# A change to a kernel

A Trainium2 kernel in raw Bass. Each change is traced through the code before it is run; then its result is given, and at the end why.

## The inputs

From the reference program:

~~~python
kernel_name = 'mk_gnn_preln_d2_gnn_r8_d6ea26'
~~~

The reference program's inputs, by name, type and shape:

~~~text
x: float32 [12500, 96]
src: int32 [400000]
dst: int32 [400000]
edge_attr_32: float32 [400000, 32]
edge_weight: float32 [400000]
L0_gnn_mW1: float32 [128, 96]
L0_gnn_mb1: float32 [96]
L0_gnn_mW2: float32 [96, 96]
L0_gnn_mb2: float32 [96]
L0_gnn_gW1: float32 [128, 96]
L0_gnn_gb1: float32 [96]
L0_gnn_gW2: float32 [96, 1]
L0_gnn_gb2: float32 [1]
L0_gnn_uW1: float32 [192, 96]
L0_gnn_ub1: float32 [96]
L0_gnn_uW2: float32 [96, 96]
L0_gnn_ub2: float32 [96]
L0_gnn_ln_g: float32 [96]
L0_gnn_ln_b: float32 [96]
L1_gnn_W0: float32 [96, 96]
L1_gnn_b0: float32 [96]
L1_gnn_W1: float32 [96, 96]
L1_gnn_b1: float32 [96]
L1_gnn_Wr0: float32 [96, 96]
L1_gnn_br0: float32 [96]
L1_gnn_Wr1: float32 [96, 96]
L1_gnn_br1: float32 [96]
~~~

## The kernel

This version passes the check below. Parts that the changes do not touch are left out, as marked.

~~~python
import contextlib
import concourse.bass as bass
import concourse.mybir as mybir
from concourse.alu_op_type import AluOpType as ALU
F32 = mybir.dt.float32
I32 = mybir.dt.int32
BF16 = mybir.dt.bfloat16
F16 = mybir.dt.float16
ACT = mybir.ActivationFunctionType
AX = mybir.AxisListType
N = 12500
E = 400000
D = 96
ED = 32
P = 128
EPS = 1e-5
TILES_PER_CHUNK = 7
CHUNK = P * TILES_PER_CHUNK
CHUNKS = -(-N // CHUNK)
NODES = CHUNKS * CHUNK
CF = TILES_PER_CHUNK * D
QUAD = 4
GROUP = 8
QUADS_PER_ITER = 4
GROUPS_PER_ITER = 2
TILES_PER_ITER = QUAD * QUADS_PER_ITER
ITERS = -(-E // (P * TILES_PER_ITER))
QUADS = ITERS * QUADS_PER_ITER
GROUPS = ITERS * GROUPS_PER_ITER
TILES = ITERS * TILES_PER_ITER
# ... lines 31 to 44 stand in the diff
PAD_TILES = (EDGES - E) // P
PAD_GROUPS = -(-(EDGES - E) // (P * GROUP))
QUAD_SPARED = [min(QUAD - 1, max(0, PAD_TILES - QUAD * s)) for s in range(QUADS_PER_ITER)]
GROUP_SPARED = [min(GROUP - 1, max(0, PAD_TILES - GROUP * b)) for b in range(GROUPS_PER_ITER)]
# ... lines 49 to 53 left out
WIDTH = 20
# ... lines 55 to 60 left out
OCTETS = SIDE_TILES // OCTET
# ... lines 62 to 64 left out
STEP_TILES = max(STEP_SIZE) * GROUP
UNIT_STEPS = 4
UNIT_GROUPS = UNIT_STEPS // 2 * PAIR_GROUPS
MAIN_GROUPS = MAIN_TILES // GROUP
# ... lines 69 to 76 left out
BANK_BLOCKS = (24, 25, 24, 25)
BANK_FIRST = (0, 24, 49, 73)
# ... lines 79 to 81 left out
BANK_Z = tuple(b * FAN + (b >= HALF_BLOCKS) for b in BANK_FIRST)
# ... lines 83 to 98 left out
PASSES = 2 * (N // WINDOW + 1)
# ... lines 100 to 107 left out
BUILD_FROM = ITERS - OCTETS
OCTET_PAIRS = OCTETS // 2
SLICES = BUILD_FROM
SLICE = SIDE_TILES // SLICES
ALL_PREP = 35
UPD_ROWS = D + 3
def after(engine, semaphore, value):
    if not (isinstance(value, int) and value <= 0):
        engine.wait_ge(semaphore, value)
class Steps:
    def __init__(self, engine, semaphore, base):
        self.engine, self.semaphore, self.base, self.n = engine, semaphore, base, 0
    def did(self, instruction):
        self.n += 1
        return instruction.then_inc(self.semaphore, 1)
    def wait(self):
        self.engine.wait_ge(self.semaphore, self.base + self.n)
# ... lines 125 to 135 left out
def build(nc, io):
    ctx = contextlib.ExitStack()
    with ctx:
# ... lines 139 to 146 left out
        def sb_in(phase, name, shape, dt=F32):
            return phase.enter_context(nc.sbuf_tensor(name, shape, dt))
# ... lines 149 to 153 left out
        mix_scale = [dram(f"mix_scale{l}", [D, NODES]) for l in range(2)]
        mix_add = [dram(f"mix_add{l}", [D, NODES]) for l in range(2)]
        feat_src = dram("feat_src", [D, NODES])
        adjacency = [dram(f"adjacency{i}", [HALF_PIECES, P, OCTETS, PIECE_Z]) for i in range(2)]
        feat_keep = [dram(f"feat_keep{l}", [D, NODES]) for l in range(2)]
# ... lines 159 to 162 left out
        acc = sb("acc", [P, ACC])
        with contextlib.ExitStack() as edges_phase:
            rel = sb_in(edges_phase, "rel", [P, TILES])
            weight = sb_in(edges_phase, "weight", [P, TILES])
            attr = [sb_in(edges_phase, f"attr{b}", [P, 2 * P]) for b in range(GROUPS_PER_ITER)]
            w_attr = sb_in(edges_phase, "w_attr", [P, QUAD * H2])
            lim_g = sb_in(edges_phase, "lim_g", [GB, 8, 4])
            diag = sb_in(edges_phase, "diag", [GB, 5, GB])
# ... lines 171 to 176 stand in the diff
            w_src = sb_in(source_phase, "w_src", [D + 1, H2])
            centring = sb_in(source_phase, "centring", [D, D])
        with contextlib.ExitStack() as edges_phase:
            prod = sb_in(edges_phase, "prod", [P, QUAD, D])
            msg = [sb_in(edges_phase, f"msg{b}", [P, QUAD, ACC_ROWS]) for b in range(2)]
            hot = [sb_in(edges_phase, f"hot{b}", [P, QUAD, WINDOW]) for b in range(2)]
        with contextlib.ExitStack() as conv_phase:
            hot_own = [sb_in(conv_phase, f"conv_hot{b}", [P, GROUP * WINDOW]) for b in range(2)]
            feat_half = sb_in(conv_phase, "feat_half", [D, HALF])
        work_end = sb("work_end", [P, 1752])
        with contextlib.ExitStack() as conv_phase:
            ring = [sb_in(conv_phase, f"ring{i}", [P, UNIT_OCTETS, PIECE_Z]) for i in range(RING)]
            rows_more = sb_in(conv_phase, "rows_more", [P, GROUP * D])
            hot_more = sb_in(conv_phase, "hot_more", [P, GROUP * WINDOW])
        with contextlib.ExitStack() as edges_phase:
            side_res = sb_in(edges_phase, "side_res", [P, 5, SIDE_TILES], BF16)
            side_z = sb_in(edges_phase, "side_z", [P, SIDE_TILES], F16)
            with contextlib.ExitStack() as prep_phase:
                never = sb_in(prep_phase, "never", [P, MASKED])
                prep_i = [sb_in(prep_phase, f"prep_i{i}", [P, SLICE], I32) for i in range(3)]
                prep = [sb_in(prep_phase, f"prep{i}", [P, SLICE]) for i in range(13)]
                prep_rel = sb_in(prep_phase, "prep_rel", [P, SLICE])
            blocks = [sb_in(edges_phase, f"blocks{h}", [P, BLOCKS, OCTET_FANS]) for h in range(2)]
            y_first = [sb_in(edges_phase, f"one_hot_src0{t}", [P, 3, P], BF16) for t in range(QUAD)]
            z_s = [[None] + [sb_in(edges_phase, f"one_hot_dst{q}{t}", [P, 2 * Z_PAD], BF16) for t in range(1, QUAD)]
# ... lines 202 to 221 left out
        base_f = sb("base_f", [P, GROUPS])
        base_i = sb("base_i", [1, GROUPS], I32)
        first_base = sb("first_base", [P, GROUPS])
# ... lines 225 to 227 left out
        pass_f = sb("pass_f", [P, PASSES])
# ... lines 229 to 238 left out
        zero = sb("zero", [P, 1])
# ... lines 240 to 276 left out
        src_ids = [sb(f"src_ids{b}", [P, GROUP], I32) for b in range(GROUPS_PER_ITER)]
        hid = [hid_all[:, QUAD * H2 * s:QUAD * H2 * (s + 1)].rearrange("p (t f) -> p t f", f=H2)
               for s in range(QUADS_PER_ITER)]
        logit = [b[:, CF:CF + QUAD] for b in buf_h]
        gate_t = [b[:, CF + QUAD:CF + 2 * QUAD] for b in buf_h]
        count_i = hid_all[:, QUAD * H2 * 3:QUAD * H2 * 3 + 2 * Z_PAD].bitcast(I32)
        rows_own = [hid_all[:, GROUP * D * b:GROUP * D * (b + 1)] for b in range(3)]
        rows_of = [[rows_own[0], rows_own[1]],
                   [feat_space[0][:, 0:GROUP * D], feat_space[1][:, 0:GROUP * D], rows_own[2], rows_more[:, :]]]
        hots_of = [[hot_own[0][:, :], x_c[0][:, 0:GROUP * WINDOW]],
                   [hot_own[1][:, :], buf_h[1][:, 0:GROUP * WINDOW], buf_b[1][:, 0:GROUP * WINDOW], hot_more[:, :]]]
        conv_g = [[t.rearrange("p (t f) -> p t f", f=D) for t in step] for step in rows_of]
        conv_s = [[t.rearrange("p (t w) -> p t w", w=WINDOW) for t in step] for step in hots_of]
        streams = hid_all[:, 3 * GROUP * D:]
        conv_ids = [streams[:, STEP_TILES * j:STEP_TILES * (j + 1)].bitcast(I32) for j in range(2)]
        conv_rel = [streams[:, STEP_TILES * j:STEP_TILES * (j + 1)] for j in range(2, 4)]
        conv_wt = [streams[:, STEP_TILES * j:STEP_TILES * (j + 1)] for j in range(4, 6)]
        side_base = streams[0:1, 6 * STEP_TILES:6 * STEP_TILES + UNIT_QUADS].bitcast(I32)
# ... lines 295 to 297 left out
        dst_i = dst_f.bitcast(I32)
        lim = setup_edges[:, TILES:TILES + 2 * GROUPS].rearrange("p (m g) -> p m g", m=2)
        span = sb("span", [GB, 2])
        top = sb("top", [P, 2])
        top_i = sb("top_i", [P, 2], I32)
        pa = ps("pa", 1024)
        pb = ps("pb", 1024)
        sg = [ps("sg0", 512), ps("sg1", 512)]
# ... lines 306 to 312 stand in the diff
        gate_ps, own_ps = pa[0:D, 0:HALF], pa[0:D, 512:512 + HALF]
        side_ps = [px[0:D, 0:FANS], const[0:D, 0:FANS]]
        side_all_ps = px[:, 4 * D:4 * D + P]
# ... lines 316 to 334 left out
        s_ids = [sem(f"ids_in{b}") for b in range(GROUPS_PER_ITER)]
        s_attr = [sem(f"attr_in{b}") for b in range(GROUPS_PER_ITER)]
        s_gath = [sem(f"gathered{s}") for s in range(QUADS_PER_ITER)]
# ... lines 338 to 340 left out
        s_prod = sem("gate_products")
        s_dotted = sem("gate_logits")
        s_tanh = sem("tanh_done")
        s_gcol = sem("gate_columns")
        s_gated = sem("gated")
        s_seg = sem("segment_sums")
        s_acc = sem("accumulated")
        s_shift = sem("windows_moved")
# ... lines 349 to 388 left out
        tb = [{k: sem(f"table{l}_{k}") for k in ("mm", "scaled", "out")} for l in range(2)]
        cv = [{k: sem(f"conv{l}_{k}") for k in
# ... lines 391 to 398 left out
        cb = [{k: sem(f"comb{l}_{k}") for k in ("in0", "in1", "steps", "kept")} for l in range(2)]
# ... lines 400 to 438 left out
        def over_chunks(eng, body, begin=0):
            for c in range(begin, 2):
                body(c, c, 0)
            with eng.Fori(1, CHUNKS // 2 - 1) as pair:
                c = eng.snap(pair * 2)
# ... lines 444 to 447 left out
        def is_at(c, *chunks):
            return isinstance(c, int) and c in chunks
# ... lines 450 to 457 left out
        def wait_apart(eng, semaphore, value):
            eng.wait_ge(semaphore, value)
            if not isinstance(value, int):
                eng.sem_inc(s_passed, 1)
        def load_rounds(eng):
            return eng.value_load(rounds_i[0:1, 0:1], min_val=1, max_val=N // WINDOW + 1)
        def gathered(it, unit, spared):
            return it * (16 * unit) + 16 * (unit - spared)
        def gathers_back(pool, semaphores, counts, s_round):
            pool.inc_swdge_sem(semaphores, counts, mode="sub").then_inc(s_round, 1)
        def edge_pass(eng, rounds, iteration, round_end=None, part=None, round_start=None, alone=0, end=None):
            with eng.Fori(0, rounds) as r:
# ... lines 470 to 480 stand in the diff
                    for h in range(2):
                        o = eng.snap(w * 2 + h) if not isinstance(w, int) else w * 2 + h
# ... lines 483 to 495 stand in the diff
                    pair(w, False)
                pair(OCTET_PAIRS - 1, True)
                if round_end:
                    round_end(r)
        def load_passes(eng):
            eng.wait_ge(s_passes, 1)
            return eng.value_load(passes_i[0:1, 0:1], min_val=1, max_val=PASSES)
# ... lines 503 to 506 left out
        def rows_gathered(m, j, slot):
            return m * (16 * GROUP) + 16 * (GROUP - CONV_SPARED[group_of(j, slot)])
        def table_chunk(c, k=0, m=TILES_PER_CHUNK):
            return table_sb[:, bass.ds(c * CF + D * k, D * m)]
        def half_chunk(t, h):
            return t[:, bass.ds(h * HALF, HALF)]
        def whole_chunk(t, c):
            return t[:, bass.ds(c * CHUNK, CHUNK)]
        def transposes(src):
            for k in range(TILES_PER_CHUNK):
                last = nc.tensor.transpose(pa[0:D, 512 * (k // 4) + P * (k % 4):512 * (k // 4) + P * (k % 4 + 1)],
                                           src[:, k * D:(k + 1) * D], ident[:, :])
            return last
        @block.sync
        def _(sp):
# ... lines 522 to 536 left out
            rounds = load_rounds(sp)
# ... lines 538 to 552 left out
            def store_blocks(o, nb, h, i):
                if i == 0:
                    wait_apart(sp, s_evac, nb * PARTS + (PARTS + EVAC_CREDIT))
# ... lines 556 to 562 stand in the diff
                            wait_apart(sp, s_gath[s], gathered(it - 1, QUAD, QUAD_SPARED[s]))
                    sp.dma_start(src_ids[b][:, :], chunk(io["src"], it * 2 + b)).then_inc(s_ids[b], 16)
                    if not first:
                        sp.wait_ge(s_attr_mm, QUADS_PER_ITER * (n - 1) + 2 * b + 2)
                    sp.dma_start(attr[b][:, :], chunk(io["attr"], it * 2 + b)).then_inc(s_attr[b], 16)
                    if build:
                        o, nb, h, _ = build
                        if not (isinstance(o, int) and o < 2):
                            store_blocks(o - 2, nb - 2, h, b)
            def load_side_edges(c, done):
                cols = bass.ds(MAIN_TILES + c * SLICE, SLICE)
                sp.dma_start(prep_i[0][:, :], io["src_side"][:, bass.ds(c * SLICE, SLICE)]).then_inc(s_prep_in, 16)
                sp.dma_start(prep_i[1][:, :], io["dst"][:, cols]).then_inc(s_prep_in, 16)
                sp.dma_start(prep_i[2][:, :], io["dst"][0:1, cols].partition_broadcast(P)).then_inc(s_prep_in, 16)
            def keep_side_rel(c, done):
                wait_apart(sp, s_prep, done * ALL_PREP + ALL_PREP)
                sp.dma_start(rel_keep[:, bass.ds(MAIN_TILES + MASKED + c * SLICE, SLICE)],
# ... lines 580 to 582 left out
            def edges_end(r):
                o0 = sp.snap(r * OCTETS)
                for h in range(2):
                    for i in range(2):
                        store_blocks(OCTETS - 2 + h, o0 + (OCTETS - 2 + h), h, i)
# ... lines 588 to 629 left out
            for l in range(2):
# ... lines 631 to 634 left out
                def load_edges(j, k, late, u=0):
                    tile0, width = GROUP * group_of(k, 0, u), GROUP * STEP_SIZE[j]
                    sp.dma_start(conv_rel[j][:, 0:width],
                                 rel_keep[:, bass.ds(late * MAIN_TILES + tile0, width)]).then_inc(s_conv_edges[j], 16)
                    sp.dma_start(conv_wt[j][:, 0:width],
                                 io["weight"][:, bass.ds(late * SIDE_TILES + tile0, width)]).then_inc(s_conv_edges[j], 16)
# ... lines 641 to 646 left out
                def load_base(u, s=cv[l]):
                    sp.dma_start(side_base, io["side_base"][0:1, bass.ds(u * UNIT_QUADS, UNIT_QUADS)]).then_inc(s["base"], 16)
                def load_mix_half(h, s=mx, l=l):
                    sp.dma_start(feat_half[:, :], half_chunk(feat_keep[l], h)).then_inc(s["in"], 16)
                    sp.dma_start(dinv_c, dinv_halves[bass.ds(h, 1), :].partition_broadcast(D)).then_inc(s["in"], 16)
# ... lines 652 to 673 left out
                sp.sem_inc(cv[l]["acc"], ACC_CREDIT)
# ... lines 675 to 735 left out
        def _(pool):
            do = Steps(pool, s_pool_const, 0)
            for fill in (lambda: pool.memset(w_attr[:, :], 0.0),
# ... lines 739 to 742 left out
                         lambda: pool.iota(count_i, pattern=[[1, 2 * Z_PAD]], base=0, channel_multiplier=0),
                         lambda: pool.memset(h_t[0][D:D + 1, :], 1.0),
                         lambda: pool.memset(h_t[1][D:D + 1, :], 1.0),
                         lambda: pool.memset(hid[0][:, :, :], 0.0),
                         lambda: pool.memset(hid[1][:, :, :], 0.0),
                         lambda: pool.memset(hid[2][:, :, :], 0.0),
                         lambda: pool.memset(zero[:, :], 0.0),
                         lambda: pool.memset(neg_half[:, :], -0.5)):
                do.did(fill())
                do.wait()
            pool.memset(acc[:, :], 0.0).then_inc(s_acc0[0], 1)
            pool.wait_ge(s_acc0[0], 1)
            def inverse_root(i, out):
# ... lines 756 to 764 left out
            rounds = load_rounds(pool)
            for p in range(2):
                pool.wait_ge(s_h_out[p], 16 * (CHUNKS // 2))
                pool.wait_ge(s_feat_src[p], 16 * (CHUNKS // 2))
            pool.memset(never[:, :], NEVER).then_inc(s_never, 1)
# ... lines 770 to 776 stand in the diff
                    if not first:
                        wait_apart(pool, s_gated, QUADS_PER_ITER * (n - 1) + s + 1)
                    for t in range(QUAD_SPARED[s] if first else 0, QUAD):
                        j = QUAD * (s % 2) + t
                        pool.indirect_dma_start(
                            out=hid[s][:, t, :], out_offset=None, in_=src_rows,
# ... lines 783 to 789 stand in the diff
            def x_plus_b(c, p, pair):
                pool.wait_ge(s_up_in[p], 32 * pair + 32)
                pool.tensor_tensor(tiles(x_c[p][:, :]), tiles(x_c[p][:, :]), per_feature(ln_b[:, :]),
                                   ALU.add).then_inc(s_x_b, 1)
            def update(c, p, pair):
# ... lines 795 to 799 left out
                pool.tensor_copy(columns(acc, c, D), zero[0:D, :].to_broadcast([D, CHUNK])).then_inc(s_acc0[1], 1)
# ... lines 801 to 808 left out
            for l in range(2):
# ... lines 810 to 812 left out
                def gather_group(n, j, slot, spared, s=cv[l], l=l):
                    wait_apart(pool, s["seg"], n + (SEG_CREDIT - PAIR_GROUPS + 1))
                    for t in range(spared, GROUP):
                        col = GROUP * slot + t
                        pool.indirect_dma_start(
                            out=conv_g[j][slot][:, t, :], out_offset=None, in_=conv_rows[l],
                            in_offset=bass.IndirectOffsetOnAxis(ap=conv_ids[j][:, col:col + 1], axis=0),
# ... lines 820 to 828 left out
                with pool.Fori(0, passes) as p:
# ... lines 830 to 834 left out
                    wait_apart(pool, cv[l]["acc"], n0 + (MAIN_GROUPS + ACC_CREDIT))
# ... lines 836 to 838 left out
                if l == 0:
                    wait_apart(pool, s_round[1], passes + 1)
                    pool.sem_inc(s_round[2], 1)
                    with pool.Fori(0, CHUNKS) as c:
                        pool.wait_ge(cb[0]["steps"], COMB_STEPS * c + COMB_READ)
                        pool.tensor_copy(columns(acc, c, D), zero[0:D, :].to_broadcast([D, CHUNK])).then_inc(s_acc0[2], 1)
        @block.tensor
        def _(pe):
            pe.wait_ge(s_pool_const, POOL_CONSTANTS)
# ... lines 848 to 851 left out
            for m, bank in ((0, pa), (1, pb)):
                for q in range(4):
                    last = nc.tensor.transpose(bank[0:GB, P * q:P * (q + 1)],
                                               lim[:, m, GB * q:GB * (q + 1)], ident[:, :])
            last.then_inc(s_setup_pe, 1)
            pe.wait_ge(s_setup, 14)
            nc.tensor.matmul(sg[0][:, 0:GB], ones[0:GB, :], diag[:, 4, :], start=True, stop=True)
            for q in range(4):
                last = nc.tensor.matmul(sg[1][:, GB * q:GB * (q + 1)], ones[0:GB, :], diag[:, q, :],
                                        start=True, stop=True)
            last.then_inc(s_setup_pe, 1)
            pe.wait_ge(s_ready, 1)
            def products(c, p):
                pe.wait_ge(s_src_ht, 4 * c + 2)
                banks = [(table_slot, k, m, D + 1, w_src) for _, k, m in TABLE_SLOTS]
                banks += [(lambda k: node_slot(table_ps, k), k, m, D, centring) for k, m in NODE_SLOTS]
                for i, (slot, k0, m, rows, w) in enumerate(banks):
                    after(pe, s_src_ev, SRC_COPIES * (c - 1) + i + 1)
                    for k in range(k0, k0 + m):
                        last = nc.tensor.matmul(slot(k), tile_cols(h_t[p], k, rows), w[:, :], start=True, stop=True)
                    last.then_inc(s_src_mm, 1)
            def source(c, p, pair):
                pe.wait_ge(s_src_h, c + 1)
                after(pe, s_src_ht, 4 * c)
# ... lines 876 to 880 left out
            rounds = load_rounds(pe)
            pe.wait_ge(s_src_ev, SRC_COPIES * CHUNKS)
            def attr_product(n, s, free):
                if s % 2 == 0:
                    pe.wait_ge(s_attr[s // 2], 16 * n + 16)
                if free:
                    pe.wait_ge(s_added, QUADS_PER_ITER * n + s - 1)
                for h in range(2):
                    last = nc.tensor.matmul(
                        attr_ps[s % 2][:, 512 * h:512 * h + 2 * H2], attr[s // 2][:, P * (s % 2):P * (s % 2 + 1)],
                        w_attr[:, 2 * H2 * h:2 * H2 * (h + 1)], start=True, stop=True)
                last.then_inc(s_attr_mm, 1)
            def bank_free(i):
# ... lines 894 to 899 stand in the diff
                    side_off[0:1, :], engines=[mybir.EngineType.PE], min_val=0, max_val=LAST_PLACE,
                    skip_runtime_bounds_check_because="DVE has bounded them")
                return [(0, *places[0:QUAD - 1]), (0, *places[QUAD - 1:])]
            def build_part(i, nb, places):
# ... lines 904 to 907 left out
                m, first, z0 = BANK_BLOCKS[b], BANK_FIRST[b], BANK_Z[b]
                flat = part_bank[i % BANKS][:, 0:WIDTH * m]
                out = flat.rearrange("p (b w) -> p b w", w=WIDTH)
                wide = z_wide[q][:, WIDTH * first:WIDTH * (first + m)]
# ... lines 912 to 915 left out
                for t in range(1, QUAD):
                    for k in range(3):
                        op = nc.tensor.matmul(out[:, :, bass.ds(places[q][t], FAN)], y_s[q][t][:, k, :],
# ... lines 919 to 925 stand in the diff
                if first:
                    for s in range(3):
                        attr_product(n, s, s == 2)
                for s in range(QUADS_PER_ITER):
                    if s + 3 < QUADS_PER_ITER:
                        attr_product(n, s + 3, True)
                    elif not last:
                        attr_product(n + 1, s + 3 - QUADS_PER_ITER, True)
# ... lines 934 to 950 stand in the diff
                pe.wait_ge(s_feat_in[p], 16 * pair + 16)
                for i in range(2):
                    out = pb[0:D, 512 * i:512 * i + HALF]
                    nc.tensor.matmul(out, upd_top[:, :], feat_in[p][:, HALF * i:HALF * (i + 1)], start=True, stop=False)
                    last = nc.tensor.matmul(out, msg_upd[:, :], half_columns(acc, c, i, D + 1), start=False, stop=True)
                last.then_inc(s_up_u, 1)
            def new_h(c, p):
                pe.wait_ge(s_up_h, c + 1)
                after(pe, s_up_ht, 4 * c)
                transposes(q_c[p]).then_inc(s_up_t, 1)
            def table_rows(c, p, l):
                after(pe, tb[l]["scaled"], 2 * (c - l))
                for k in range(TILES_PER_CHUNK):
                    nodes = tile_cols(h_t[p], k, D) if l == 0 else node_cols(h_t[p], k, D)
                    last = nc.tensor.matmul(node_slot(rows_ps(l, p), k), nodes, conv_w[l][:, 0:D], start=True, stop=True)
                last.then_inc(tb[l]["mm"], 1)
            def update(c, p, pair):
# ... lines 968 to 970 left out
                for k in range(TILES_PER_CHUNK):
                    last = nc.tensor.matmul(node_slot(sg, k, D + 1), node_cols(u_t, k, UPD_ROWS), upd_w2[:, :],
                                            start=True, stop=True)
                last.then_inc(s_up_mm, 1)
# ... lines 975 to 989 left out
            for l in range(2):
                pe.wait_ge(tb[l]["scaled"], 2 * CHUNKS)
                def segment(k, j, m, slot, n0, u=0, s=cv[l]):
                    if slot == 0 and k >= 2:
                        pe.wait_ge(s["acc"], n0 + group_of(k - 1, ACC_CREDIT, u))
# ... lines 995 to 1042 left out
                def combine(c, p, pair, l=l):
# ... lines 1044 to 1046 left out
                    else:
                        pe.wait_ge(cb[1]["steps"], COMB_STEPS * c + COMB_STEPS)
                        after(pe, s_final, 2 * (c - 1))
                        for k in range(TILES_PER_CHUNK):
                            last = nc.tensor.transpose(node_slot(out_ps[p], k), node_cols(h_t[p], k, D), ident[0:D, 0:D])
                        last.then_inc(s_out_t, 1)
                over_chunks(pe, combine)
        @block.scalar
        def _(act):
            act.wait_ge(s_pool_const, POOL_CONSTANTS)
# ... lines 1057 to 1080 left out
            def source(c, p, pair):
                act.wait_ge(s_src_t, c + 1)
                after(act, s_src_mm, SRC_COPIES * (c - 1))
# ... lines 1084 to 1086 left out
            act.wait_ge(s_setup, SETUP_STEPS)
# ... lines 1088 to 1090 left out
            rounds = load_rounds(act)
            def gelu(n, s):
                act.wait_ge(s_added, QUADS_PER_ITER * n + s + 1)
                flat = hid[s][:, :, :].rearrange("p t f -> p (t f)")
                nc.scalar.activation(flat, flat, ACT.Gelu).then_inc(s_gelu, 1)
            def tanh(n, s, free):
                act.wait_ge(s_dotted, QUADS_PER_ITER * n + s + 1)
                if free:
                    act.wait_ge(s_gated, QUADS_PER_ITER * n + s - 1)
                nc.scalar.activation(gate_t[s % 2][:, :], logit[s % 2][:, :], ACT.Tanh,
                                     bias=gate_b2_half[:, 0:1], scale=0.5).then_inc(s_tanh, 1)
            def weigh(n, s):
                act.wait_ge(s_gcol, QUADS_PER_ITER * n + s + 1)
                m = msg[s % 2]
# ... lines 1105 to 1107 left out
            def keep_part(i, nb, h, w):
# ... lines 1109 to 1111 left out
                act.wait_ge(s_built, nb * PARTS + (i + 1 + BUILT_CREDIT))
                m, first = BANK_BLOCKS[b], BANK_FIRST[b]
                nc.scalar.activation(
# ... lines 1115 to 1121 stand in the diff
                    tanh(n, 0, False)
                for s in range(QUADS_PER_ITER):
                    weigh(n, s)
                    if build:
                        keep_part(2 * s, *build[1:])
                    if s + 1 < QUADS_PER_ITER:
                        tanh(n, s + 1, not (first and s == 0))
                    elif not last:
                        tanh(n + 1, 0, True)
                    if s + 2 < QUADS_PER_ITER:
                        gelu(n, s + 2)
                    elif not last:
                        gelu(n + 1, s + 2 - QUADS_PER_ITER)
                    if build:
                        keep_part(2 * s + 1, *build[1:])
# ... lines 1137 to 1143 left out
            act.wait_ge(s_never, 1)
            act.dma_start(rel_keep[:, MAIN_TILES:MAIN_TILES + MASKED], never[:, :]).then_inc(s_rel_out, 16)
            def prepared(c, done):
# ... lines 1147 to 1153 stand in the diff
                after(act, s_up_mm, c)
                for i in range(2):
                    nc.scalar.activation(u_t[0:D, HALF * i:HALF * (i + 1)], pb[0:D, 512 * i:512 * i + HALF],
                                         ACT.Gelu, bias=upd_b1[:, 0:1]).then_inc(s_up_g, 1)
                nc.scalar.activation(u_t[GATE_ROW:ACC_ROWS, :], acc[GATE_ROW:ACC_ROWS, bass.ds(c * CHUNK, CHUNK)],
                                     ACT.Copy).then_inc(s_up_g, 1)
            def new_h(c, p, pair):
                act.wait_ge(s_up_t, c + 1)
                after(act, tb[0]["mm"], c - 1)
# ... lines 1163 to 1179 left out
            for l in range(2):
                act.wait_ge(tb[l]["scaled"], 2 * CHUNKS)
                if l == 0:
                    for h in range(2):
                        act.wait_ge(s_block_out[h], rounds * (32 * OCTET_PAIRS) + 32)
# ... lines 1185 to 1234 left out
        def _(dve):
# ... lines 1236 to 1266 left out
            do = Steps(dve, s_setup, 0)
# ... lines 1268 to 1270 left out
            by_group = rel[:, :].rearrange("p (g t) -> p g t", t=GROUP)
            do.did(v.tensor_reduce(lim[:, 0, :], by_group, AX.X, ALU.min))
            do.did(v.tensor_reduce(lim[:, 1, :], by_group, AX.X, ALU.max))
            padded = rel[:, 0:PAD_GROUPS * GROUP]
            masked = dst_f[:, 0:PAD_GROUPS * GROUP]
            do.did(v.scalar_tensor_tensor(out=masked, in0=padded, scalar=float(N), in1=padded,
                                          op0=ALU.is_lt, op1=ALU.mult))
            do.wait()
            do.did(v.tensor_reduce(lim[:, 1, 0:PAD_GROUPS], masked.rearrange("p (g t) -> p g t", t=GROUP),
                                   AX.X, ALU.max))
            source(0, 0, 0)
            dve.wait_ge(s_setup_pe, 2)
            do.did(v.tensor_reduce(lim_g[:, 0, :], pa[0:GB, 0:512].rearrange("g (q p) -> g q p", p=P), AX.X, ALU.min))
            do.did(v.tensor_reduce(lim_g[:, 1, :], pb[0:GB, 0:512].rearrange("g (q p) -> g q p", p=P), AX.X, ALU.max))
            do.wait()
            do.did(v.tensor_tensor(lim_g[:, 2, :], lim_g[:, 1, :], lim_g[:, 0, :], ALU.subtract))
            do.wait()
            do.did(v.tensor_reduce(span[:, 0:1], lim_g[:, 2, :], AX.X, ALU.max))
            dve.wait_ge(s_pool_const, POOL_CONSTANTS)
            for q in range(4):
                do.did(v.tensor_scalar(diag[:, q, :], ident[0:GB, 0:GB], lim_g[:, 0, q:q + 1], None, ALU.mult))
            do.wait()
            do.did(v.tensor_scalar(diag[:, 4, :], ident[0:GB, 0:GB], span[:, 0:1], None, ALU.mult))
            dve.wait_ge(s_setup_pe, 3)
# ... lines 1295 to 1301 stand in the diff
            do.did(v.tensor_scalar(top_i[:, 1:2], top_i[:, 0:1], WINDOW_LOG2, None, ALU.arith_shift_right))
            do.wait()
            do.did(v.tensor_scalar(rounds_i[:, :], top_i[:, 1:2], 1, None, ALU.add))
            do.did(v.tensor_scalar(centring[:, :], ident[0:D, 0:D], -1.0 / D, None, ALU.add))
            dve.wait_ge(s_weights, 16 * WEIGHT_LOADS)
            do.wait()
            assert do.n == SETUP_STEPS
# ... lines 1309 to 1321 stand in the diff
                if flag is not None:
                    do.did(v.tensor_scalar(side_flag[:, :], flag, 0.0, None, ALU.is_equal))
                do.wait()
                do.did(v.tensor_copy(base_i[:, :], base_f[0:1, :]))
                do.wait()
            do = Steps(dve, s_counts, 0)
            do.did(v.tensor_copy(iota_f[:, :], count_i[:, 0:WINDOW]))
            do.did(v.tensor_copy(iota_lo[:, :], count_i[:, 0:P]))
            do.did(v.tensor_scalar(pass_f[:, :], count_i[:, 0:PASSES], float(WINDOW), None, ALU.mult))
# ... lines 1331 to 1333 left out
            for i0 in range(0, WIDE_Z, 2 * Z_PAD):
                i1 = min(i0 + 2 * Z_PAD, WIDE_Z)
                do.did(v.tensor_scalar(iota_wide[:, i0:i1], count_i[:, 0:i1 - i0], float(i0), None, ALU.add))
# ... lines 1337 to 1339 left out
            rounds = load_rounds(dve)
            v.tensor_tensor(by_group, by_group, first_base[:, :].unsqueeze(2).to_broadcast([P, GROUPS, GROUP]),
                            ALU.subtract).then_inc(s_window, 1)
            dve.wait_ge(s_window, 1)
            v.tensor_reduce(w2_mean[:, 0:1], upd_w2[:, 0:D], AX.X, ALU.add).then_inc(s_w2, 1)
# ... lines 1345 to 1347 left out
            v.tensor_tensor(upd_w2[:, 0:D], upd_w2[:, 0:D], w2_mean[:, 1:2].to_broadcast([UPD_ROWS, D]),
# ... lines 1349 to 1351 left out
            def dst_quad(it, s):
                return rel[:, bass.ds(it * TILES_PER_ITER + QUAD * s, QUAD)].unsqueeze(2).to_broadcast([P, QUAD, WINDOW])
            def add(it, n, s):
                i = QUADS_PER_ITER * n + s
                dve.wait_ge(s_gath[s], gathered(it, QUAD, QUAD_SPARED[s]))
# ... lines 1357 to 1360 left out
            def dot(n, s, first):
# ... lines 1362 to 1365 left out
                v.tensor_tensor(prod[:, :, :], hid[s][:, :, D:H2],
                                gate_w2_now.unsqueeze(1).to_broadcast([P, QUAD, D]), ALU.mult).then_inc(s_prod, 1)
                dve.wait_ge(s_prod, i + 1)
                v.tensor_reduce(logit[s % 2][:, :], prod[:, :, :], AX.X, ALU.add).then_inc(s_dotted, 1)
            def gate(it, n, s, free):
                i = QUADS_PER_ITER * n + s
                m = msg[s % 2]
                if free:
                    dve.wait_ge(s_seg, i - 1)
                v.tensor_tensor(hot[s % 2][:, :, :], iota.unsqueeze(1).to_broadcast([P, QUAD, WINDOW]),
                                dst_quad(it, s), ALU.is_equal)
                v.tensor_copy(m[:, :, DEG_ROW], weight[:, bass.ds(it * TILES_PER_ITER + QUAD * s, QUAD)])
                dve.wait_ge(s_tanh, i + 1)
                v.tensor_scalar(m[:, :, GATE_ROW], gate_t[s % 2][:, :], 0.5, 0.5, ALU.mult, ALU.add).then_inc(s_gcol, 1)
            def pick_sides(o, nb):
                cols = bass.ds(o * OCTET, OCTET)
# ... lines 1382 to 1386 left out
            def spread_sides(q, t0, nb):
# ... lines 1388 to 1391 left out
                for t in (t0, t0 + 1):
# ... lines 1393 to 1395 left out
                    else:
                        v.tensor_scalar(z_s[q][t][:, :], iota_z[:, :], place, None, ALU.is_equal)
                    v.scalar_tensor_tensor(out=y_s[q][t][:, :, :], in0=iota_lo[:, :].unsqueeze(1).to_broadcast([P, 3, P]),
# ... lines 1399 to 1407 stand in the diff
                    dot(n, 0, True)
                for s in range(QUADS_PER_ITER):
# ... lines 1410 to 1419 stand in the diff
                        spread_sides(0, 2 * (s - 2), ahead[1])
                    if s + 1 < QUADS_PER_ITER:
                        dot(n, s + 1, False)
                    elif not last:
                        dot(n + 1, 0, False)
                    if s + 2 < QUADS_PER_ITER:
# ... lines 1426 to 1435 stand in the diff
                return ap.rearrange("p (q t) -> p q t", t=QUAD)
            def side_part(f, c):
                return side_res[:, f, bass.ds(c * SLICE, SLICE)]
            def side_edges(c, done):
                do = Steps(dve, s_prep, done * ALL_PREP)
                cols = bass.ds(MAIN_TILES + c * SLICE, SLICE)
                w_out = [side_part(1 + k, c) for k in range(3)]
                quad_base = by_quad(base_e)[:, :, 0:1].to_broadcast([P, SLICE // QUAD, QUAD])
# ... lines 1444 to 1451 left out
                do.did(v.tensor_tensor(by_quad(dl), by_quad(dst_e), quad_base, ALU.subtract))
                do.did(v.tensor_tensor(by_quad(off), by_quad(base_e), quad_base, ALU.subtract))
                do.did(v.tensor_tensor(rest, weight[:, cols], w_out[0], ALU.subtract))
                do.wait()
                do.did(v.tensor_scalar(q_a, q_a, ROUNDER, None, ALU.add))
                do.did(v.tensor_scalar(off, off, 0.0, float(LAST_PLACE), ALU.max, ALU.min))
# ... lines 1458 to 1460 left out
                do.did(v.tensor_tensor(dl, dl, off, ALU.subtract))
                do.did(v.tensor_tensor(w_out[2], rest, w_out[1], ALU.subtract))
                do.did(v.tensor_copy(side_part(4, c), off))
                do.wait()
                do.did(v.scalar_tensor_tensor(out=k_a, in0=q_a, scalar=-float(TILES_PER_CHUNK), in1=src_f,
# ... lines 1466 to 1528 left out
            dve.wait_ge(s_prep_out, rounds * (16 * SLICES) + 16)
# ... lines 1530 to 1602 left out
            for l in range(2):
# ... lines 1604 to 1607 left out
                def spread_group(n, j, slot, s=cv[l]):
                    dve.wait_ge(s["seg"], n + (SEG_CREDIT - PAIR_GROUPS + 1))
                    cols = slice(GROUP * slot, GROUP * (slot + 1))
                    v.tensor_tensor(conv_s[j][slot], iota_now[:, :].unsqueeze(1).to_broadcast([P, GROUP, WINDOW]),
                                    conv_rel[j][:, cols].unsqueeze(2).to_broadcast([P, GROUP, WINDOW]),
                                    ALU.is_equal).then_inc(s["hot"], 1)
                    dve.wait_ge(s["hot"], n + 1)
# ... lines 1615 to 1621 left out
                def add_group(k, j, slot, n0, late, chained, u=0, s=cv[l]):
                    g = group_of(k, slot, u)
                    start = dve.value_load(base_i[0:1, bass.ds(late * LATE_GROUPS + g, 1)], min_val=0, max_val=NODES)
                    window = acc[0:D, bass.ds(start, WINDOW)]
                    dve.wait_ge(s["acc"], n0 + g + ACC_CREDIT)
                    after(dve, s_chain, chained)
                    dve.wait_ge(s["seg"], n0 + group_of(k, STEP_SIZE[j], u) + SEG_CREDIT)
                    v.tensor_tensor(window, window, sg[j][0:D, WINDOW * slot:WINDOW * (slot + 1)],
                                    ALU.add).then_inc(s["acc"], 1)
                def add_side(t0, t1, nu, groups, s=cv[l]):
# ... lines 1632 to 1634 left out
                    _, starts = nc.values_load_multi_w_load_instructions(
                        side_base[0:1, t0:t1], engines=[mybir.EngineType.DVE], min_val=0, max_val=N - 1,
                        skip_runtime_bounds_check_because="they are destinations of edges, and so nodes")
                    dve.wait_ge(s["out"], nu + (1 + OUT_CREDIT))
                    dve.wait_ge(s["acc"], groups + ACC_CREDIT)
                    for t, start in zip(range(t0, t1), starts):
                        window = acc[0:D, bass.ds(start, WIDTH)]
                        after(dve, s_chain, t)
                        v.tensor_tensor(window, window, side_out[:, WIDTH * t:WIDTH * (t + 1)], ALU.add).then_inc(s_chain, 1)
# ... lines 1644 to 1683 left out
                    place_windows(Steps(dve, cv[l]["shift"], p * 4), iota_now[:, :], pass_shift[:, bass.ds(p, 1)],
                                  pass_f[:, bass.ds(p, 1)])
# ... lines 1686 to 1739 left out
def kernel(x, src, dst, edge_attr_32, edge_weight, **w):
# ... lines 1741 to 1783 left out
    for name, a in arrays.items():
        a = np.ascontiguousarray(a)
        in_map["in_" + name] = a
        io[name] = nc.dram_tensor("in_" + name, a.shape, mybir.dt.from_np(a.dtype), kind="ExternalInput").ap()
    io["out"] = nc.dram_tensor("out_nodes", [CHUNKS, P, CF], F32, kind="ExternalOutput").ap()
# ... lines 1789 to 1791 left out
~~~

## The check

Each version is built for the chip and then run in the instruction-level simulator with its race detector on. The run must end, and the outputs must be finite and agree with the reference within bounds. A version can fail by a data race, a semaphore race, a deadlock, NaN or inf, wrong values, a read of memory that it has not written, or a refusal by the build. The simulator fills memory that was never written with NaN and refuses most reads of bytes that still belong to an earlier tile.

## Change 1, to the kernel above

~~~diff
--- before.py
+++ after.py
@@ -31,14 +31,19 @@
 EDGES = TILES * P
 WINDOW = 64
 WINDOW_LOG2 = 6
-ACC = NODES + WINDOW
+SPAN_ITERS = 2
+SPANS = ITERS // SPAN_ITERS
+SPAN_GROUPS = GROUPS // SPANS
+LAST_OFFSET = 96
+SPAN = LAST_OFFSET + WINDOW
+ACC = N + SPAN
 GATE_ROW = D
 DEG_ROW = D + 1
 ACC_ROWS = D + 2
 H2 = 2 * D
 GB = GROUPS // 4
 WEIGHT_LOADS = 17 + QUAD
-SETUP_STEPS = 21
+SETUP_STEPS = 28
 POOL_CONSTANTS = 12
 COUNT_COPIES = 10
 MIX_STEPS = 6
@@ -171,6 +176,10 @@
             msg_w2_t = sb_in(edges_phase, "msg_w2_t", [D, D + 1])
             upd_bottom = sb_in(edges_phase, "upd_bottom", [D, D])
             iota_z = sb_in(edges_phase, "iota_z", [P, 2 * Z_PAD], F16)
+            span_base = sb_in(edges_phase, "span_base", [P, SPANS])
+            span_now = sb_in(edges_phase, "span_now", [1, SPANS])
+            span_i = sb_in(edges_phase, "span_i", [1, SPANS], I32)
+            offset_i = sb_in(edges_phase, "offset_i", [1, GROUPS], I32)
         table_sb = sb("table_sb", [P, BLOCKS * D])
         with contextlib.ExitStack() as source_phase:
             s_c0 = sb_in(source_phase, "s_c0", [P, TILES_PER_CHUNK * H2])
@@ -306,7 +315,7 @@
         bd = ps("bd", 1024)
         px, const = bd[:, 0:512], bd[:, 512:1024]
         iota, gate_w2_now = iota_now[:, :], gate_w2[:, :]
-        sums = [sg[0][:, WINDOW * g:WINDOW * (g + 1)] for g in range(GROUPS_PER_ITER)]
+        sums = sg[0][0:ACC_ROWS, 0:SPAN]
         part_bank = [px, const, sg[1]]
         attr_ps = [pa, pb]
         table_ps = [px[:, 0:4 * D], const[:, WINDOW + D:WINDOW + 4 * D]]
@@ -470,11 +479,12 @@
                 n0 = eng.snap(r * ITERS)
                 o0 = eng.snap(r * OCTETS)
                 w0 = eng.snap(r * OCTET_PAIRS)
+                s0 = eng.snap(r * SPANS)
                 def prepare(c, ahead):
                     done = eng.snap(r * SLICES + c)
                     if part:
                         part(c, done)
-                    iteration(c, n0 + c, isinstance(c, int) and c == 0, False, None, ahead)
+                    iteration(c, n0 + c, c == 0, False, None, ahead, c % SPAN_ITERS, s0 + c // SPAN_ITERS)
                     if end:
                         end(c, done)
                 def pair(w, final):
@@ -483,13 +493,12 @@
                         last = final and h == 1
                         it = o + BUILD_FROM
                         iteration(it, n0 + it, False, last, (o, eng.snap(o0 + o), h, eng.snap(w0 + w)),
-                                  None if last else (o + 1, eng.snap(o0 + o + 1)))
+                                  None if last else (o + 1, eng.snap(o0 + o + 1)), h,
+                                  eng.snap(s0 + w + BUILD_FROM // SPAN_ITERS))
                 if round_start:
                     round_start(r)
-                prepare(0, None)
-                with eng.Fori(1, SLICES - 1) as c:
-                    prepare(c, None)
-                prepare(SLICES - 1, (0, o0))
+                for c in range(SLICES):
+                    prepare(c, (0, o0) if c == SLICES - 1 else None)
                 for w in range(alone):
                     pair(w, False)
                 with eng.Fori(alone, OCTET_PAIRS - 1) as w:
@@ -556,7 +565,7 @@
                 kept = blocks[h][:, :, :].rearrange("p (i c b) z -> p i c (b z)", i=2, c=HALF_PIECES)
                 sp.dma_start(adjacency[i][:, :, bass.ds(o, 1), :].rearrange("c p q z -> p c (q z)"),
                              kept[:, i, :, :]).then_inc(s_block_out[h], 16)
-            def edges(it, n, first, last, build, ahead):
+            def edges(it, n, first, last, build, ahead, half, span):
                 for b in range(GROUPS_PER_ITER):
                     if not first:
                         for s in (2 * b, 2 * b + 1):
@@ -770,7 +779,7 @@
             pool.wait_ge(s_counts, COUNT_COPIES)
             for p in range(2):
                 pool.wait_ge(s_table_out[p], 16 * (CHUNKS // 2))
-            def gather(it, n, first, last, build, ahead):
+            def gather(it, n, first, last, build, ahead, half, span):
                 for s in range(QUADS_PER_ITER):
                     if s % 2 == 0:
                         wait_apart(pool, s_ids[s // 2], 16 * n + 16)
@@ -783,7 +792,7 @@
                             in_offset=bass.IndirectOffsetOnAxis(ap=src_ids[s // 2][:, j:j + 1], axis=0),
                         ).then_inc(s_gath[s], 16)
             def gather_end(r):
-                wait_apart(pool, s_acc, r * GROUPS + GROUPS)
+                wait_apart(pool, s_acc, r * SPANS + SPANS)
                 gathers_back(pool, s_gath, [gathered(ITERS - 1, QUAD, less) for less in QUAD_SPARED], s_round[0])
             pool.sem_inc(s_round[0], 1)
             edge_pass(pool, rounds, gather, gather_end)
@@ -894,6 +903,11 @@
                 if i >= BANKS:
                     return i - BANKS + 1
                 return max(j for j in range(PARTS) if j % BANKS == i) + 1 - PARTS
+            def load_offsets(it):
+                _, offsets = nc.values_load_multi_w_load_instructions(
+                    offset_i[0:1, bass.ds(it * GROUPS_PER_ITER, GROUPS_PER_ITER)], engines=[mybir.EngineType.PE],
+                    min_val=0, max_val=LAST_OFFSET, skip_runtime_bounds_check_because="DVE has bounded them")
+                return offsets
             def load_places(nb):
                 wait_apart(pe, s_pick, nb + 1)
                 _, places = nc.values_load_multi_w_load_instructions(
@@ -919,7 +933,8 @@
                                               z_s[q][t][:, z0:z0 + FAN * m].rearrange("p (b d) -> p b d", d=FAN),
                                               start=False, stop=(t == QUAD - 1 and k == 2))
                 op.then_inc(s_built, 1)
-            def edges(it, n, first, last, build, ahead):
+            def edges(it, n, first, last, build, ahead, half, span):
+                offset = load_offsets(it)
                 if build:
                     nb = build[1]
                     places = load_places(nb)
@@ -934,17 +949,19 @@
                     if build:
                         build_part(2 * s, nb, places)
                     pe.wait_ge(s_gated, QUADS_PER_ITER * n + s + 1)
-                    if s % 2 == 0 and not (first and s == 0):
-                        pe.wait_ge(s_acc, GROUPS_PER_ITER * n + s // 2)
+                    if half == 0 and s == 0:
+                        if not first:
+                            pe.wait_ge(s_acc, span)
+                        nc.tensor.matmul(sums, zero[:, :].to_broadcast([P, ACC_ROWS]), first_base[:, 0:SPAN], start=True, stop=False)
                     for t in range(QUAD):
-                        op = nc.tensor.matmul(sums[s // 2][0:ACC_ROWS, :], msg[s % 2][:, t, :],
-                                              hot[s % 2][:, t, :], start=(s % 2 == 0 and t == 0),
-                                              stop=(s % 2 == 1 and t == QUAD - 1))
+                        op = nc.tensor.matmul(sg[0][0:ACC_ROWS, bass.ds(offset[s // 2], WINDOW)], msg[s % 2][:, t, :],
+                                              hot[s % 2][:, t, :], start=False,
+                                              stop=(half == SPAN_ITERS - 1 and s == QUADS_PER_ITER - 1 and t == QUAD - 1))
                     op.then_inc(s_seg, 1)
                     if build:
                         build_part(2 * s + 1, nb, places)
             def edges_end(r):
-                pe.wait_ge(s_acc, r * GROUPS + GROUPS)
+                pe.wait_ge(s_acc, r * SPANS + SPANS)
                 pe.wait_ge(s_evac, r * (PARTS * OCTETS) + (PARTS * OCTETS + EVAC_CREDIT))
             edge_pass(pe, rounds, edges, edges_end)
             def hidden(c, p, pair):
@@ -1115,7 +1132,7 @@
                     blocks[h][:, first:first + m, WIDTH * q:WIDTH * (q + 1)],
                     part_bank[i % BANKS][:, 0:WIDTH * m].rearrange("p (b w) -> p b w", w=WIDTH),
                     ACT.Copy).then_inc(s_evac, 1)
-            def edges(it, n, first, last, build, ahead):
+            def edges(it, n, first, last, build, ahead, half, span):
                 if first:
                     gelu(n, 0)
                     gelu(n, 1)
@@ -1147,7 +1164,7 @@
                 act.wait_ge(s_prep, done * ALL_PREP + ALL_PREP)
                 act.wait_ge(s_prep_out, done * 16 + 32)
             act.wait_ge(s_rel_out, 32)
-            edge_pass(act, rounds, edges, lambda r: act.wait_ge(s_acc, r * GROUPS + GROUPS),
+            edge_pass(act, rounds, edges, lambda r: act.wait_ge(s_acc, r * SPANS + SPANS),
                       end=prepared)
             def hidden(c):
                 act.wait_ge(s_up_u, c + 1)
@@ -1295,7 +1312,23 @@
             do.did(v.tensor_reduce(top[:, 0:1], sg[0][:, 0:GB], AX.X, ALU.max))
             do.did(v.tensor_copy(first_base[:, :], sg[1][:, 0:GROUPS]))
             do.wait()
-            do.did(v.tensor_scalar(top[:, 1:2], top[:, 0:1], 0.0, None, ALU.max))
+            do.did(v.tensor_reduce(span_base[:, :], first_base[:, :].rearrange("p (s g) -> p s g", g=SPAN_GROUPS),
+                                   AX.X, ALU.min))
+            do.wait()
+            by_span = span_base[:, :].unsqueeze(2).to_broadcast([P, SPANS, SPAN_GROUPS])
+            in_spans = [t.rearrange("p (s g) -> p s g", g=SPAN_GROUPS) for t in (base_f[:, :], first_base[:, :])]
+            do.did(v.tensor_tensor(in_spans[0], in_spans[1], by_span, ALU.subtract))
+            do.wait()
+            do.did(v.tensor_scalar(offset_i[:, :], base_f[0:1, :], float(LAST_OFFSET), None, ALU.min))
+            do.wait()
+            do.did(v.tensor_scalar(base_f[:, :], base_f[:, :], -float(LAST_OFFSET), 0.0, ALU.add, ALU.max))
+            do.wait()
+            do.did(v.tensor_reduce(top[:, 1:2], base_f[:, PAD_TILES // GROUP:], AX.X, ALU.max))
+            do.did(v.tensor_tensor(first_base[:, :], first_base[:, :], base_f[:, :], ALU.subtract))
+            do.wait()
+            do.did(v.tensor_tensor(top[:, 0:1], top[:, 0:1], top[:, 1:2], ALU.add))
+            do.wait()
+            do.did(v.tensor_scalar(top[:, 1:2], top[:, 0:1], 0.0, float(N), ALU.max, ALU.min))
             do.wait()
             do.did(v.tensor_copy(top_i[:, 0:1], top[:, 1:2]))
             do.wait()
@@ -1309,13 +1342,6 @@
             dve.sem_inc(s_ready, 1)
             over_chunks(dve, source, begin=1)
             new_source(CHUNKS - 1, (CHUNKS - 1) % 2)
-            def add_window(it, n, g, rows, first, s_sum, value, s_done):
-                start = dve.value_load(base_i[0:1, bass.ds(it * GROUPS_PER_ITER + g, 1)], min_val=0, max_val=NODES)
-                window = acc[0:rows, bass.ds(start, WINDOW)]
-                if not first:
-                    dve.wait_ge(s_done, GROUPS_PER_ITER * n + g)
-                dve.wait_ge(s_sum, value)
-                v.tensor_tensor(window, window, sums[g][0:rows, :], ALU.add).then_inc(s_done, 1)
             def place_windows(do, slots, shift, flag):
                 do.did(v.tensor_scalar(slots, iota_f[:, :], shift, None, ALU.add))
                 do.did(v.tensor_scalar(base_f[:, :], first_base[:, :], shift, float(N), ALU.add, ALU.min))
@@ -1399,9 +1425,13 @@
                                            scalar=side_now[:, 0, QUAD * q + t:QUAD * q + t + 1],
                                            in1=side_now[:, 1:4, QUAD * q + t].unsqueeze(2).to_broadcast([P, 3, P]),
                                            op0=ALU.is_equal, op1=ALU.mult).then_inc(s_yz, 1)
-            def window_sum(it, n, g, first):
-                add_window(it, n, g, ACC_ROWS, first, s_seg, QUADS_PER_ITER * n + 2 * g + 2, s_acc)
-            def edges(it, n, first, last, build, ahead):
+            def span_sum(it, n, span):
+                start = dve.value_load(span_i[0:1, bass.ds(it // SPAN_ITERS, 1)], min_val=0, max_val=N)
+                total = acc[0:ACC_ROWS, bass.ds(start, SPAN)]
+                after(dve, s_acc, span)
+                dve.wait_ge(s_seg, QUADS_PER_ITER * (n + SPAN_ITERS))
+                v.tensor_tensor(total, total, sums, ALU.add).then_inc(s_acc, 1)
+            def edges(it, n, first, last, build, ahead, half, span):
                 if first:
                     add(it, n, 0)
                     add(it, n, 1)
@@ -1410,10 +1440,6 @@
                     if s == 2 and ahead:
                         pick_sides(*ahead)
                     gate(it, n, s, not (first and s < 2))
-                    if s == 0 and not first:
-                        window_sum(it - 1, n - 1, 1, False)
-                    if s == 2:
-                        window_sum(it, n, 0, first)
                     if s < 2 and build:
                         spread_sides(1, 2 * s, build[1])
                     if s >= 2 and ahead:
@@ -1426,10 +1452,18 @@
                         add(it, n, s + 2)
                     elif not last:
                         add(it + 1, n + 1, s + 2 - QUADS_PER_ITER)
+                    if s == 0 and half == 0 and not first:
+                        span_sum(it - SPAN_ITERS, n - SPAN_ITERS, span - 1)
                 if last:
-                    window_sum(it, n, 1, False)
+                    span_sum(it - (SPAN_ITERS - 1), n - (SPAN_ITERS - 1), span)
             def edges_start(r):
-                place_windows(Steps(dve, s_shift, r * 3), iota, pass_f[:, bass.ds(r, 1)], None)
+                do = Steps(dve, s_shift, r * 5)
+                shift = pass_f[:, bass.ds(r, 1)]
+                place_windows(do, iota, shift, None)
+                do.did(v.tensor_scalar(span_now[:, :], span_base[0:1, :], shift[0:1, :], float(N), ALU.add, ALU.min))
+                do.wait()
+                do.did(v.tensor_copy(span_i[:, :], span_now[:, :]))
+                do.wait()
                 wait_apart(dve, s_round[0], r + 1)
             src_f, dst_e, base_e, q_a, q_b, k_a, low, dl, ok, rest, k_b, c_a, off = (t[:, :] for t in prep)
             def by_quad(ap):
~~~

### Trace

1. Hunks in order.
- Constants: SPAN_ITERS 2, LAST_OFFSET 96, SPAN 160, ACC = N+160, SETUP_STEPS 28.
- SBUF: `span_base`, `span_now`, `span_i`, `offset_i` in the first edges phase.
- PSUM: `sums` becomes `sg[0][0:ACC_ROWS, 0:SPAN]`.
- `edge_pass`: `s0`, two new arguments, and the prepare loop unrolled over SLICES.
- SP and Pool: new signatures; Pool's `s_acc` target is now in SPANS.
- PE: `load_offsets`, a zeroing matmul, accumulation at a register offset, and one `s_acc` wait per span.
- ACT: new signature and end wait.
- DVE setup: offsets, clipped bases, the bound on rounds.
- DVE pass: `add_window` and `window_sum` go, `span_sum` comes, `edges_start` takes 5 steps on `s_shift`.

2. Sizes. ITERS = ceil(400000/2048) = 196, GROUPS 392, TILES 3136, SPANS 98, SPAN_GROUPS 4, GB 98. PAD_TILES = 1408/128 = 11, PAD_GROUPS 2, CHUNKS 14, NODES 12544. ACC goes from 12608 to 12660, still past the 12544 columns that the chunks read. `pool.memset(acc[:, :], 0.0)` covers the new columns.

3. Do the four tensors still fit under what overlays them? The phase closes before `table_sb`, which takes 98·96·4 = 37632 bytes if BLOCKS is the banks' sum of 98. The phase holds rel and weight 25088, attr 2048, w_attr 3072, lim_g 128, diag 1960, msg_w2_t 388 and upd_bottom 384, in all 33068. `iota_z` is at most 1536, because `count_i` must fit in the last 768 words of hid_all. The additions are 392·3+1568 = 2744. The total is 37348, so at least 284 bytes remain before padding. That list assumes no left-out line adds to the phase. The growth stays inside the footprint of `table_sb`; only acc's 208 bytes are net growth, and the whole total cannot be formed.

4. Setup count. The new `did` calls are span_base, the difference, offset_i, the excess, the reduce into top, first_base and the top sum: seven. The final max/min replaces an existing step. 21+7 = 28, so the assert holds. PE's `wait_ge(s_setup, 14)` counts steps that come earlier.

5. Setup hazards. Is `base_f` overwritten while still read? `offset_i` reads it, `do.wait()` follows, then the in-place excess, then another wait. The reduce and the first_base subtraction only read it. `top[:, 0:1]` is summed after a wait. Each dependent pair has a wait between.

6. Arithmetic. With s the span's minimum and f the group's base, offset = min(f-s, 96), excess = max(f-s-96, 0) and new f = f-excess = s+offset. So the window in PSUM and the `rel` subtraction agree. Relative positions grow by at most the largest excess, which is added to `top`. The clip to N gives at most 12500/64+1 = 196 rounds, which is load_rounds' maximum.

7. Padding. Group 0 is all padding and its base may be large. Its offset clips to 96, and `base_f[:, PAD_TILES // GROUP:]` starts at group 1, so its excess stays out of top. Span 0's minimum comes from groups 1 to 3. Group 0's rel then stays large and matches no slot. The exact pad value is in a left-out line.

8. `offset_i` on PE. Written by DVE in setup; `dve.sem_inc(s_ready, 1)` follows the last `do.wait()`, and PE has `pe.wait_ge(s_ready, 1)`. `bass.ds(it*2, 2)` ends at 392 for it = 195. In bounds and ordered.

9. Zeroing matmul. The operands are `zero` (in Pool's constants, awaited by PE) and `first_base[:, 0:160]` of 392 columns, in SBUF and finite. The output is 98×160 in one 2 KiB bank. The Trainium skill's PSUM page says `first_mm` clears the bits of the bank on the written quadrants and sets those it writes. Later `start=False` writes at columns 0..96+63 = 159 therefore add. A register offset in the output is the form `build_part` already has.

10. First trips. c=0: half 0, first, no `s_acc` wait, zero, accumulate; `s_seg` reaches 4. c=1: half 1, `s_seg` 8, stop at s=3, t=3. c=2: PE waits `s_acc >= s0+1`. DVE at s=0 calls `span_sum(0, n-2, s0)`, waiting `s_seg >= 4n` = 8, then increments to s0+1. The PSUM read thus follows the last write and precedes the next zeroing, with no same-bank overlap.

11. Can that wait close a cycle? DVE reaches span_sum after gate(n,0), dot(n,1) and add(n,2). add(n,2) needs `attr_product(n,2)`, issued at n-1, s=3. attr_product(n,3) stands before the `s_acc` wait and needs `s_added >= 4n+2`, from adds at n-1, s=2 and s=3. gelu(n,1) is on ACT at n-1, s=3. `spread_sides(1, 0, …)` can need only PE parts of the earlier octet. Pool's gathers wait on `s_gated` of n-1. Nothing DVE needs lies behind PE's wait.

12. Middle and end. In pair w, `it = o + BUILD_FROM`; parity holds if OCTETS is even, as the pair loop with h in 0, 1 requires, since 196 is even. The span there is s0+w+BUILD_FROM//2. The last: it=195, `span_sum(194, …, s0+97)` waits `s_seg >= 4(n+1)`, and `s_acc` ends at r·98+98. All three end waits say SPANS. PE of the next round has passed that wait, so skipping it at `first` is sound.

13. acc. `after(dve, s_acc, span)` orders overlapping read-modify-writes on DVE, where the skill says same-engine program order is not visibility. Start at most 12500, plus 160 = 12660 = ACC. A clipped span starts past every node, so nothing matches there.

14. `span_i`. Steps on `s_shift`: two instructions, base_i, span_now, span_i, that is 5 = `r * 5`, with a wait before the load. No other printed line waits on `s_shift`.

15. Unrolling. c is now an integer; 0 and SLICES-1 were integers already, so the integer branches are existing forms. SP's `wait_apart` on `s_gath` with an integer drops increments of `s_passed`; no printed line waits on that. Register use of the extra snaps, and `it // SPAN_ITERS` on an expression, rest on the builder and are not decided here. A left-out wait on `s_acc` in GROUPS would hang; none is printed.

16. Weighing. No fault closes against the printed lines. The riskiest new access is the shared `sums` bank across two iterations, closed by `pe.wait_ge(s_acc, span)` and `dve.wait_ge(s_seg, QUADS_PER_ITER * (n + SPAN_ITERS))`. What remains is builder limits and an unseen `s_acc` wait. The forecast is a pass.

Verdict before the run: it passes the check (chance of passing: 77 in 100).

### Result

The version passed the check. It also gave the right result on a Trainium2 chip.

## Why change 1 passed

A near version failed with a data race:

~~~text
RaceCondition: Single-core race (core 0)
READ(nothing) without proper synchronization with prior op WRITE(prod) which is DVE instruction #188, but this READ is only synchronized with DVE instructions through #187.
Prior Instruction I-11459 : DVE TensorTensor wait:S[gate_logits]>=R[DVE_tmp_11440] out=[dt.float32@prod_set:[[384, 128], [1, 384]]] in=[dt.float32@hid_set+864:[[3072, 128], [192, 4], [1, 96]], dt.float32@gate_w2_set:[[96, 128], [0, 4], [1, 96]]] op=AluOpType.mult  update:S[gate_products]++1
[cut]
~~~

From that version to this one:

~~~diff
--- before.py
+++ after.py
@@ -45,5 +45,5 @@
 WEIGHT_LOADS = 17 + QUAD
 SETUP_STEPS = 28
-POOL_CONSTANTS = 13
+POOL_CONSTANTS = 12
 COUNT_COPIES = 10
 MIX_STEPS = 6
@@ -181,5 +181,4 @@
             span_i = sb_in(edges_phase, "span_i", [1, SPANS], I32)
             offset_i = sb_in(edges_phase, "offset_i", [1, GROUPS], I32)
-            nothing = sb_in(edges_phase, "nothing", [P, ACC_ROWS])
         table_sb = sb("table_sb", [P, BLOCKS * D])
         with contextlib.ExitStack() as source_phase:
@@ -758,5 +757,4 @@
                          lambda: pool.memset(hid[2][:, :, :], 0.0),
                          lambda: pool.memset(zero[:, :], 0.0),
-                         lambda: pool.memset(nothing[:, :], 0.0),
                          lambda: pool.memset(neg_half[:, :], -0.5)):
                 do.did(fill())
@@ -955,5 +953,5 @@
                         if not first:
                             pe.wait_ge(s_acc, span)
-                        nc.tensor.matmul(sums, nothing[:, :], first_base[:, 0:SPAN], start=True, stop=False)
+                        nc.tensor.matmul(sums, zero[:, :].to_broadcast([P, ACC_ROWS]), first_base[:, 0:SPAN], start=True, stop=False)
                     for t in range(QUAD):
                         op = nc.tensor.matmul(sg[0][0:ACC_ROWS, bass.ds(offset[s // 2], WINDOW)], msg[s % 2][:, t, :],
@@ -1326,5 +1324,5 @@
             do.did(v.tensor_scalar(base_f[:, :], base_f[:, :], -float(LAST_OFFSET), 0.0, ALU.add, ALU.max))
             do.wait()
-            do.did(v.tensor_reduce(top[:, 1:2], base_f[:, :], AX.X, ALU.max))
+            do.did(v.tensor_reduce(top[:, 1:2], base_f[:, PAD_TILES // GROUP:], AX.X, ALU.max))
             do.did(v.tensor_tensor(first_base[:, :], first_base[:, :], base_f[:, :], ALU.subtract))
             do.wait()
~~~

The easiest place to break was the SBUF phase that holds the four new tensors. It closes before `table_sb`, so `table_sb` reuses its bytes, and matmuls of the edge pass read some of its tensors.

Counting `iota_z` at its bound of 1536 bytes, the phase holds 33068 + 1536 + 2744 = 37348 bytes per partition, below the 37632 of `table_sb`. The near version added `nothing`, 98·4 = 392 bytes, last in the phase. At that bound it ends at 37740, past `table_sb`, where `prod` begins after `source_phase` closes.

The message names this pair: READ(nothing) against WRITE(prod), DVE instruction #188. The zeroing matmul read `nothing[:, :]` after `dot` wrote `prod`, and no wait orders the two because the code treats them as separate tensors.

This version reads `zero[:, :].to_broadcast([P, ACC_ROWS])` instead. `zero` comes from `sb(...)`, outside every phase, is filled by Pool, and PE waits for it with `POOL_CONSTANTS`. The rule, from the code and the message, is that a tensor which must keep its value through the pass must not share bytes with one written there. The shared accumulation across two iterations is ordered by `pe.wait_ge(s_acc, span)` and the `s_seg` wait in `span_sum`.

The trace in hindsight. The forecast was right. Step 3 decided it: the sum of 37348 against 37632 leaves 284 bytes at the bound for `iota_z`, and the message shows that the near version's 392 do not fit. Step 9 adds that the zeroing operand is `zero`, one of Pool's constants. Step 3 assumed no left-out line adds to the phase; the printed line numbers leave none between the tensors it lists. Step 15 left register use and the indexing to the builder, and steps 7 and 15 leaned on left-out lines; the pass settles these for the build and the simulator, and the right result on a chip covers that run. Step 16 ranked the shared bank above the footprint where the near version broke.

To carry over. When a change adds a tensor to a closed phase whose bytes later tensors reuse, sum the phase against what overlays it, and check that every tensor still read later ends before the first one written during those reads.
